# Final residual phase of the graph network kernel: the residual shift moves from the Vector engine to GpSimd, which runs it skewed against the output scatter

A Trainium2 kernel in raw Bass, reviewed for correctness before it was run.

## The reference

~~~python
import numpy as np
import jax
import jax.numpy as jnp
def _softmax(x, axis=-1):
    return jax.nn.softmax(x, axis=axis)
def _gelu(x):
    return jax.nn.gelu(x, approximate=True)
def _silu(x):
    return jax.nn.silu(x)
def _sigmoid(x):
    return jax.nn.sigmoid(x)
def _layernorm(x, axis=-1, eps=1e-05):
    m = jnp.mean(x, axis=axis, keepdims=True)
    v = jnp.var(x, axis=axis, keepdims=True)
    return (x - m) / jnp.sqrt(v + eps)
def _scatter_add(tgt, idx, src, axis=0):
    return tgt.at[idx].add(src)
def _segment_sum(src, seg, n):
    return jax.ops.segment_sum(src, seg, n)
kernel_name = 'mk_gnn_resnorm_d1_gnn_r32_0cc6e7'
def setup_inputs(seed: int=0):
    np.random.seed(seed)
    _w = jnp.asarray
    def _rec_inputs():
        import jax
        import jax.numpy as jnp
        _gk = jax.random.key(seed)
        x = -0.000202 + 1 * jax.random.normal(jax.random.fold_in(_gk, 1), (50000, 128), jnp.float32)
        src = jax.random.randint(jax.random.fold_in(_gk, 2), (50000,), 0, 50000, jnp.int32)
        dst = jnp.minimum((50000 * jax.random.uniform(jax.random.fold_in(_gk, 3), (50000,)) ** 2.0).astype(jnp.int32), 49999)
        _o = jnp.argsort(dst, stable=True)
        src = src[_o]
        dst = dst[_o]
        return (x, src, dst)
    x, src, dst = _rec_inputs()
    def _L0_gnn_setup():
        import jax, jax.numpy as jnp
        import numpy as np
        N = 50000
        E = 18750
        C = 128
        M = 128
        D = 4
        EPS = 1e-05
        SLOPE = 0.2
        def _lrelu(x):
            return jnp.where(x >= 0, x, SLOPE * x)
        def _layernorm(x, g, b):
            mu = jnp.mean(x, axis=-1, keepdims=True)
            var = jnp.var(x, axis=-1, keepdims=True)
            return (x - mu) * jax.lax.rsqrt(var + EPS) * g + b
        key = jax.random.key(seed)
        ks = jax.random.split(key, 18)
        s = 0.02
        inp = {'x': jax.random.normal(ks[0], (N, C), jnp.float32), 'edge_index': jax.random.randint(ks[1], (2, E), 0, N, dtype=jnp.int32), 'eW1': jax.random.normal(ks[2], (D, 2 * C, M), jnp.float32) * s, 'eb1': jnp.zeros((D, M), jnp.float32), 'eW2': jax.random.normal(ks[3], (D, M, M), jnp.float32) * s, 'eb2': jnp.zeros((D, M), jnp.float32), 'eW3': jax.random.normal(ks[4], (D, M, M), jnp.float32) * s, 'eg': jnp.ones((D, M), jnp.float32), 'ebt': jnp.zeros((D, M), jnp.float32), 'nW1': jax.random.normal(ks[5], (D, C + M, C), jnp.float32) * s, 'nb1': jnp.zeros((D, C), jnp.float32), 'nW2': jax.random.normal(ks[6], (D, C, C), jnp.float32) * s, 'nb2': jnp.zeros((D, C), jnp.float32), 'nW3': jax.random.normal(ks[7], (D, C, C), jnp.float32) * s, 'ng': jnp.ones((D, C), jnp.float32), 'nbt': jnp.zeros((D, C), jnp.float32)}
        return inp
    _L0_gnn_all = _L0_gnn_setup()
    _L0_gnn_in = {k: v for k, v in _L0_gnn_all.items() if k in ('eW1', 'eb1', 'eW2', 'eb2', 'eW3', 'eg', 'ebt', 'nW1', 'nb1', 'nW2', 'nb2', 'nW3', 'ng', 'nbt')}
    del _L0_gnn_all
    return {'x': x, 'src': src, 'dst': dst, 'L0_gnn_eW1': _L0_gnn_in['eW1'], 'L0_gnn_eb1': _L0_gnn_in['eb1'], 'L0_gnn_eW2': _L0_gnn_in['eW2'], 'L0_gnn_eb2': _L0_gnn_in['eb2'], 'L0_gnn_eW3': _L0_gnn_in['eW3'], 'L0_gnn_eg': _L0_gnn_in['eg'], 'L0_gnn_ebt': _L0_gnn_in['ebt'], 'L0_gnn_nW1': _L0_gnn_in['nW1'], 'L0_gnn_nb1': _L0_gnn_in['nb1'], 'L0_gnn_nW2': _L0_gnn_in['nW2'], 'L0_gnn_nb2': _L0_gnn_in['nb2'], 'L0_gnn_nW3': _L0_gnn_in['nW3'], 'L0_gnn_ng': _L0_gnn_in['ng'], 'L0_gnn_nbt': _L0_gnn_in['nbt']}
def reference(x, src, dst, L0_gnn_eW1, L0_gnn_eb1, L0_gnn_eW2, L0_gnn_eb2, L0_gnn_eW3, L0_gnn_eg, L0_gnn_ebt, L0_gnn_nW1, L0_gnn_nb1, L0_gnn_nW2, L0_gnn_nb2, L0_gnn_nW3, L0_gnn_ng, L0_gnn_nbt):
    import jax
    import jax.numpy as jnp
    def _L0_gnn_ref(x, edge_index, eW1, eb1, eW2, eb2, eW3, eg, ebt, nW1, nb1, nW2, nb2, nW3, ng, nbt):
        import jax, jax.numpy as jnp
        import numpy as np
        N = 50000
        E = 18750
        C = 128
        M = 128
        D = 4
        EPS = 1e-05
        SLOPE = 0.2
        def _lrelu(x):
            return jnp.where(x >= 0, x, SLOPE * x)
        def _layernorm(x, g, b):
            mu = jnp.mean(x, axis=-1, keepdims=True)
            var = jnp.var(x, axis=-1, keepdims=True)
            return (x - mu) * jax.lax.rsqrt(var + EPS) * g + b
        src, dest = (edge_index[0], edge_index[1])
        depth = eW1.shape[0]
        n = x.shape[0]
        for i in range(depth):
            msg = jnp.concatenate((x[dest], x[src]), axis=-1)
            msg = _lrelu(msg @ eW1[i] + eb1[i])
            msg = _lrelu(msg @ eW2[i] + eb2[i])
            msg = _layernorm(msg @ eW3[i], eg[i], ebt[i])
            aggr = jax.ops.segment_sum(msg, dest, num_segments=n)
            h = jnp.concatenate((x, aggr), axis=-1)
            h = _lrelu(h @ nW1[i] + nb1[i])
            h = _lrelu(h @ nW2[i] + nb2[i])
            x = _layernorm(h @ nW3[i], ng[i], nbt[i])
        return x
    edge_index = jnp.stack([src, dst])
    x = _layernorm(x + _L0_gnn_ref(x, edge_index, L0_gnn_eW1, L0_gnn_eb1, L0_gnn_eW2, L0_gnn_eb2, L0_gnn_eW3, L0_gnn_eg, L0_gnn_ebt, L0_gnn_nW1, L0_gnn_nb1, L0_gnn_nW2, L0_gnn_nb2, L0_gnn_nW3, L0_gnn_ng, L0_gnn_nbt), axis=-1)
    return x
_drawn_inputs = setup_inputs
def setup_inputs(seed=0):
    import zlib
    import numpy as np
    out = dict(_drawn_inputs(seed))
    spreads = {'L0_gnn_eb1': (0.0, 0.1),
     'L0_gnn_eb2': (0.0, 0.1),
     'L0_gnn_eg': (1.0, 0.2),
     'L0_gnn_ebt': (0.0, 0.29),
     'L0_gnn_nb1': (0.0, 0.1),
     'L0_gnn_nb2': (0.0, 0.1),
     'L0_gnn_ng': (1.0, 0.2),
     'L0_gnn_nbt': (0.0, 0.1)}
    factors = {}
    for name, (base, spread) in spreads.items():
        noise = np.random.default_rng([zlib.crc32(name.encode()), seed]).standard_normal(out[name].shape)
        drawn = base * np.exp(spread * noise) if base else spread * noise
        out[name] = jnp.asarray(drawn.astype(out[name].dtype))
    for name, factor in factors.items():
        out[name] = (out[name] * factor).astype(out[name].dtype)
    return out
~~~

## The kernel before

This version passed the check below.

Parts that the change does not touch are left out, as marked.

~~~python
from contextlib import ExitStack
import concourse.bass as bass
from concourse import mybir
from concourse.alu_op_type import AluOpType as ALU
ACT = mybir.ActivationFunctionType
F32 = mybir.dt.float32
BF16 = mybir.dt.bfloat16
F16 = mybir.dt.float16
I32 = mybir.dt.int32
AX = mybir.AxisListType
P = 128
TILES = 4
GROUP = P * TILES
GROUP_BITS = 9
SLOTS = 2
EPS = 1e-5
SLOPE = 0.2
DMA = 16
EB1, EB2, NB1, NB2, XG, XB = range(6)
VECS = 8
POOL_CONSTS, DVE_CONSTS = 11, 8
EW1_DST, EW1_SRC, EW2, EW3, NW1_X, NW1_AGG, NW2, NW3 = range(8)
def done(k):
    return k + 1 + SLOTS
def prev(k):
    return k + SLOTS
def free(k):
    return k + 1
def over(rounds, size=DMA):
    return (rounds + 1) * size
def skewed(eng, groups, stages):
    deepest = max(lag for lag, _ in stages)
    pairs = groups // SLOTS
    def steps(i, always):
        for u in range(SLOTS):
            for lag, fn in stages:
                if always or 0 <= i * SLOTS + u - lag < groups:
                    fn(i + (u - lag) // SLOTS, (u - lag) % SLOTS)
    first = -(-deepest // SLOTS)
    assert first < pairs
    for i in range(first):
        steps(i, False)
    with eng.Fori(first, pairs) as i:
        steps(i, True)
    for i in range(pairs, pairs + first):
        steps(i, False)
def gnn_kernel(nc, x, src, dst, eW1, eb1, eW2, eb2, eW3, eg, ebt, nW1, nb1, nW2, nb2, nW3, ng, nbt, out):
    N, C = x.shape
    E = src.shape[0]
    L = eW2.shape[0]
    assert L >= 3
    assert C == P and GROUP == 1 << GROUP_BITS
    GE = -(-E // (SLOTS * GROUP)) * SLOTS
    GN = -(-N // (SLOTS * GROUP)) * SLOTS
    EP, NP = GE * GROUP, GN * GROUP
    PAIRS_E, PAIRS_N = GE // SLOTS, GN // SLOTS
    NT = GE * TILES
    PADS = max(EP - E, 1)
    assert GE <= P and GN <= P and EP <= NP and NP > N
    LAST_ROWS = N - (GN - 1) * GROUP
    assert 0 < LAST_ROWS and LAST_ROWS % TILES == 0
    LAST_P = LAST_ROWS // TILES
    CHUNKS = next(c for c in range(6, NT + 1) if NT % c == 0)
    CW, CT = EP // CHUNKS, NT // CHUNKS
    def scratch(name, shape, dt):
        return nc.dram_tensor(name, shape, dt, kind="Internal").ap()
    x_perm = scratch("x_perm", [NP, C], F32)
    x_state = scratch("x_state", [NP, C], F32)
    aggT = scratch("aggT", [P, NP], F32)
    dst_sorted = scratch("dst_sorted", [EP + 2, 1], I32)
    src_sorted = scratch("src_sorted", [EP + 2, 1], I32)
    rel_dram = scratch("rel_dram", [GE, GROUP], BF16)
    base_dram = scratch("base_dram", [GE, TILES], I32)
    number_dram = scratch("number_dram", [NP, 1], I32)
    old_dram = scratch("old_dram", [NP, 1], I32)
    x_in_groups = x[0:(GN - 1) * GROUP, :].rearrange("(g p t) c -> g p (t c)", p=P, t=TILES)
    x_in_last = x[(GN - 1) * GROUP:N, :].rearrange("(p t) c -> p (t c)", t=TILES)
    with ExitStack() as ctx:
        def sb(name, shape, dt=F32):
            return ctx.enter_context(nc.sbuf_tensor(name, shape, dt))
        def sem(name):
            return ctx.enter_context(nc.semaphore(name))
# ... lines 83 to 103 left out
        W = sb("W", [P, 8, C])
# ... lines 105 to 153 left out
        bank = [ctx.enter_context(nc.psum_tensor(f"bank{b}", [P, GROUP], F32)) for b in range(8)]
# ... lines 155 to 244 left out
        PER = SLOTS * GROUP // NT
# ... lines 246 to 267 left out
        def _(sp):
# ... lines 269 to 317 left out
            sp.wait_ge(s_reld, DMA)
            sp.dma_start(rel_all[:, :], rel_dram.rearrange("(a g) f -> a (g f)", a=1).to_broadcast([P, EP])).then_inc(s_rela, DMA)
            sp.wait_ge(s_num, 7)
            sp.dma_start(number_dram.rearrange("(g f) o -> g (f o)", f=GROUP), number_i[0:GN, :]).then_inc(s_numd, DMA)
            def x_load(i, first=False, last=False):
                for u in range(SLOTS):
                    if not first:
# ... lines 325 to 335 left out
            sp.wait_ge(s_azero, DMA)
            def layer(l, state, last=False):
                sp.wait_ge(n_h3P, l * GN + SLOTS)
                for k, w in ((EW2, eW2), (EW3, eW3), (NW2, nW2), (NW3, nW3)):
# ... lines 340 to 342 left out
                for rows_of, v in ((msg_gain, eg), (msg_shift, ebt)):
                    sp.dma_start(rows_of[:, :], v[bass.ds(l, 1), :].to_broadcast([P, C])).then_inc(s_wload, DMA)
                for u in range(SLOTS):
                    sp.wait_ge(p_put[u], PAIRS_N * (TILES * DMA))
                for u in range(SLOTS):
                    sp.wait_ge(s_st[u], over(l * PAIRS_N))
                sp.sem_inc(passed["sp"], 1)
                def load_windows(i, u):
# ... lines 351 to 353 left out
                    for t in range(TILES):
                        base = sp.value_load(base_row[0:1, bass.ds(g * TILES + t, 1)], min_val=0, max_val=EP - P)
                        sp.dma_start(win_rows[:, u, t, :], state[bass.ds(base, P), :]).then_inc(s_win[u], DMA)
                skewed(sp, GE, [(0, load_windows)])
                sp.wait_ge(s_agg, over((l + 1) * GE + 1))
# ... lines 359 to 373 left out
                def load_residual(i, u):
                    g = i * SLOTS + u
                    sp.wait_ge(f_y, free(g))
                    sp.dma_start(slot(win_rows, u), group_of(perm_groups, g)).then_inc(f_r[u], DMA)
                skewed(sp, GN, [(0, load_nodes), (1, load_sums), (4, load_residual) if last else (6, store_nodes)])
            new_groups = x_state.rearrange("(g p t) c -> g p (t c)", p=P, t=TILES)
# ... lines 380 to 383 left out
            for u in range(SLOTS):
                sp.wait_ge(v_put[u], PAIRS_N * (TILES * DMA))
            sp.dma_start(num_idx[:, :, :], old_dram.rearrange("(g p t) o -> p g (t o)", p=P, t=TILES)).then_inc(v_table, DMA)
            layer(L - 1, x_state, last=True)
        @block.gpsimd
        def _(pool):
# ... lines 390 to 410 left out
            with pool.If(is_unsorted != 0):
                pool.wait_ge(q_rank, 1)
                with pool.Fori(0, NT) as j:
# ... lines 414 to 417 left out
                    pool.sem_inc(passed["pool"], 1)
                    nc.gpsimd.indirect_dma_start(dst_sorted, bass.IndirectOffsetOnAxis(st_rank, 0), st_dst, None).then_inc(q_put, DMA)
                    nc.gpsimd.indirect_dma_start(src_sorted, bass.IndirectOffsetOnAxis(st_rank, 0), st_src, None).then_inc(q_put, DMA)
                    pool.wait_ge(q_put, (j + 1) * (2 * DMA))
                    pool.sem_inc(passed["pool"], 1)
            with pool.Else():
                pool.nop()
            pool.wait_ge(s_numi, 1)
            def renumber_rows(i, u, first=False):
                g = i * SLOTS + u
                if not first:
# ... lines 429 to 434 left out
                for t in range(TILES):
                    nc.gpsimd.indirect_dma_start(x_perm, bass.IndirectOffsetOnAxis(gather_idx[:, u, t:t + 1], 0), x_rows[:, u, t, :], None).then_inc(p_put[u], DMA)
            for u in range(SLOTS):
                renumber_rows(0, u, first=True)
# ... lines 439 to 441 left out
            for u in range(SLOTS):
                pool.wait_ge(p_put[u], PAIRS_N * (TILES * DMA))
            def gather_sources(layer, state):
                def gather(i, u):
# ... lines 446 to 452 left out
                    for t in range(TILES):
                        nc.gpsimd.indirect_dma_start(src_rows[:, u, t, :], None, state, bass.IndirectOffsetOnAxis(gather_idx[:, u, t:t + 1], 0)).then_inc(s_src[u], DMA)
                with pool.Fori(0, PAIRS_E) as i:
                    for u in range(SLOTS):
# ... lines 457 to 461 left out
            def fetch_numbers(i, u):
# ... lines 463 to 468 left out
                for t in range(TILES):
                    nc.gpsimd.indirect_dma_start(new_idx[:, u, t:t + 1], None, number_dram, bass.IndirectOffsetOnAxis(gather_idx[:, u, t:t + 1], 0)).then_inc(m_got[u], DMA)
            def keep_numbers(i, u):
                g = i * SLOTS + u
# ... lines 473 to 478 left out
            def later_layer(l):
                for u in range(SLOTS):
                    pool.wait_ge(s_st[u], over(l * PAIRS_N))
                pool.sem_inc(passed["pool"], 1)
                gather_sources(l, x_state)
            later_layer(1)
            for u in range(SLOTS):
                pool.wait_ge(s_src[u], 2 * PAIRS_E * (TILES * DMA))
            def scatter_ids(i, u, first=False):
                g = i * SLOTS + u
                if not first:
                    pool.wait_ge(v_put[u], i * (TILES * DMA))
                    pool.sem_inc(passed["pool"], 1)
                    nc.gpsimd.tensor_scalar(node_ids[:, u, :], node_ids[:, u, :], float(SLOTS * GROUP), None, ALU.add).then_inc(v_ids, 1)
                nc.gpsimd.tensor_copy(gather_idx[:, u, :], num_idx[:, bass.ds(g, 1), :].rearrange("p a t -> p (a t)")).then_inc(v_stage, 1)
                pool.wait_ge(v_stage, g + 1)
                if not first:
                    pool.wait_ge(v_ids, g + (1 - SLOTS))
                pool.sem_inc(passed["pool"], 1)
                for t in range(TILES):
                    nc.gpsimd.indirect_dma_start(old_dram, bass.IndirectOffsetOnAxis(gather_idx[:, u, t:t + 1], 0), node_ids[:, u, t:t + 1], None).then_inc(v_put[u], DMA)
            for u in range(SLOTS):
                scatter_ids(0, u, first=True)
            with pool.Fori(1, PAIRS_N) as i:
                for u in range(SLOTS):
                    scatter_ids(i, u)
            for u in range(SLOTS):
                pool.wait_ge(v_put[u], PAIRS_N * (TILES * DMA))
            with pool.Fori(2, L) as l:
                later_layer(l)
            pool.wait_ge(v_table, DMA)
            for u in range(SLOTS):
                pool.wait_ge(s_src[u], L * PAIRS_E * (TILES * DMA))
            def scatter_out(i, u, first=False):
                g = i * SLOTS + u
                if not first:
                    pool.wait_ge(f_put[u], i * (TILES * DMA))
                    pool.sem_inc(f_out, 1)
                nc.gpsimd.tensor_copy(gather_idx[:, u, :], num_idx[:, bass.ds(g, 1), :].rearrange("p a t -> p (a t)")).then_inc(f_idx, 1)
                pool.wait_ge(f_idx, g + 1)
                pool.wait_ge(f_new, done(g))
                pool.sem_inc(passed["pool"], 1)
                for t in range(TILES):
                    nc.gpsimd.indirect_dma_start(out, bass.IndirectOffsetOnAxis(gather_idx[:, u, t:t + 1], 0), new_rows[:, u, t, :], None,
                                                 bounds_check=N - 1, oob_is_err=False).then_inc(f_put[u], DMA)
            pool.sem_inc(f_out, SLOTS)
            for u in range(SLOTS):
                scatter_out(0, u, first=True)
            with pool.Fori(1, PAIRS_N) as i:
                for u in range(SLOTS):
                    scatter_out(i, u)
            for u in range(SLOTS):
                pool.wait_ge(f_put[u], PAIRS_N * (TILES * DMA))
        @block.tensor
        def _(pe):
            for s in (e_srcP, e_dstP, e_h1P, e_h2P, e_h3P, e_sumP, n_xP, n_h1P, n_h2P, n_h3P):
                pe.sem_inc(s, SLOTS)
            pe.wait_ge(s_const, POOL_CONSTS)
            pe.wait_ge(s_cst2, DVE_CONSTS)
            pe.wait_ge(s_dis, 2)
            nc.tensor.matmul(bank[0][0:1, 0:1], disorder[0:GE, :], ones[0:GE, 0:1], start=True, stop=True).then_inc(s_dsum, 1)
            pe.wait_ge(s_vload, 7 * DMA)
            nc.tensor.transpose(bank[1][:, 0:L * VECS], vec_rows[:, :], ident[0:L * VECS, 0:L * VECS]).then_inc(s_vT, 1)
            def columns(b, rows_of, n, signal, step):
                for t in range(TILES):
                    part = rows_of[0:n, t * P:(t + 1) * P] if step == 1 else rows_of[0:n, t:GROUP:TILES]
                    mm = nc.tensor.transpose(bank[b][:, t * n:(t + 1) * n], part, ident[0:n, 0:n])
                mm.then_inc(signal, 1)
            for n, (b, r) in enumerate(((2, g_hi), (3, g_lo), (4, g_src))):
                pe.wait_ge(s_colr, n + 1)
                columns(b, r, GE, s_colP, 1)
            pe.wait_ge(s_run, 3)
            nc.tensor.matmul(bank[5][0:GE, 0:1], after[0:GE, 0:GE], row_sum[0:GE, 0:1], start=True, stop=True).then_inc(s_offP, 1)
            nc.tensor.matmul(bank[6][:, :], zeros_b[:, 0:P], zeros_b[:, :], start=True, stop=False, skip_group_check=True)
            pe.sem_inc(h_P, SLOTS)
            with pe.Fori(0, PAIRS_E) as i:
                for u in range(SLOTS):
                    pe.wait_ge(h_lo, i * SLOTS + u + 1)
                    for t in range(TILES):
                        mm = nc.tensor.matmul(bank[6][:, :], mask_hi[u][:, t, :], mask_lo[u][:, t, :], start=False, stop=False, skip_group_check=True)
                    mm.then_inc(h_P, 1)
            nc.tensor.matmul(bank[6][:, :], zeros_b[:, 0:P], zeros_b[:, :], start=False, stop=True, skip_group_check=True).then_inc(h_all, 1)
            pe.wait_ge(s_rel, 2)
            columns(7, g_rel, GE, s_relP, 1)
            pe.wait_ge(s_node, 3)
            nc.tensor.matmul(bank[0][0:GN, 1:2], after[0:GN, 0:GN], row_sum[0:GN, 1:2], start=True, stop=True)
            nc.tensor.matmul(bank[0][0:GN, 2:3], ones[0:GN, 0:GN], row_sum[0:GN, 1:2], start=True, stop=True).then_inc(s_noffP, 1)
            pe.wait_ge(s_vall, 1)
            pe.wait_ge(s_num, 6)
# ... lines 568 to 574 left out
            with pe.Fori(0, L) as l:
# ... lines 576 to 592 left out
                def eh1_product(i, u):
# ... lines 594 to 597 left out
                    pe.wait_ge(e_dstT, done(k))
                    nc.tensor.matmul(bank[B_H1][:, :], W[:, EW1_DST, :], dstT[:, u, :], start=False, stop=True).then_inc(e_h1P, 1)
                def eh2_product(i, u):
                    k = edge(i, u)
                    pe.wait_ge(e_h1, done(k))
                    pe.wait_ge(e_h2b, prev(k))
                    nc.tensor.matmul(bank[B_H2][:, :], W[:, EW2, :], eh1[:, u, :], start=True, stop=True).then_inc(e_h2P, 1)
                def eh3_product(i, u):
                    k = edge(i, u)
# ... lines 607 to 627 left out
                def x_turn(i, u):
                    k = node(i, u)
                    pe.wait_ge(s_x[u], (l * PAIRS_N + i + 1) * DMA)
                    pe.wait_ge(n_xT, prev(k))
                    turn(bank[B_SRC], x_rows, u, n_xP)
                def nh1_product(i, u):
# ... lines 634 to 636 left out
                    nc.tensor.matmul(bank[B_H1][:, :], W[:, NW1_X, :], xT[:, u, :], start=True, stop=False)
                    pe.wait_ge(s_a[u], (l * PAIRS_N + i + 1) * DMA)
                    nc.tensor.matmul(bank[B_H1][:, :].rearrange("c (t p) -> c t p", t=TILES), W[:, NW1_AGG, :], aT[:, u, :].rearrange("c (p t) -> c t p", t=TILES), start=False, stop=True).then_inc(n_h1P, 1)
                def nh2_product(i, u):
                    k = node(i, u)
                    pe.wait_ge(n_h1, done(k))
                    pe.wait_ge(n_h2b, prev(k))
                    nc.tensor.matmul(bank[B_H2][:, :], W[:, NW2, :], nh1[:, u, :], start=True, stop=True).then_inc(n_h2P, 1)
                def nh3_product(i, u):
                    k = node(i, u)
# ... lines 647 to 653 left out
        def _(act):
# ... lines 655 to 657 left out
            act.wait_ge(s_rela, DMA)
            nc.scalar.dma_start(aggT.rearrange("p (r c) -> p r c", c=C), zeros[:, None, :].to_broadcast([P, NP // C, C])).then_inc(s_azero, DMA)
            act.wait_ge(s_cst2, DVE_CONSTS)
            act.wait_ge(s_azero, DMA)
            act.wait_ge(s_rows, 3)
            def layer(l, last=False):
                act.wait_ge(s_wts, l + 1)
                act.sem_inc(passed["act"], 1)
# ... lines 666 to 740 left out
                def f_deviate(i, u):
                    g = i * SLOTS + u
                    act.wait_ge(f_mv, done(g))
                    act.wait_ge(f_new, free(g))
                    nc.scalar.activation(frs[:, u, :], fmv[:, u, :, 1], ACT.Sqrt, bias=eps_col[:, :]).then_inc(f_sd, 1)
                def f_norm(i, u):
                    g = i * SLOTS + u
                    act.wait_ge(f_ms, done(g))
                    act.wait_ge(f_out, free(g))
                    for t in range(TILES):
# ... lines 751 to 759 left out
        def rank_edges(dve):
# ... lines 761 to 769 left out
            for c in range(CHUNKS):
                lo, hi = c * CT, (c + 1) * CT
                dve.wait_ge(q_chunk, (c + 1) * DMA)
                dve.wait_ge(q_used, c)
                nc.vector.tensor_copy(chunk_f, chunk_i).then_inc(q_conv, 1)
                dve.wait_ge(q_conv, c + 1)
                if c:
                    with dve.Fori(0, lo) as j:
                        count(c, j)
                with dve.Fori(lo, hi) as j:
                    at = bass.ds((j - lo) * P, P)
                    count(c, j)
                    nc.vector.tensor_scalar(equal, chunk_f[:, at], dcol_f[:, bass.ds(j, 1)], None, ALU.is_equal).then_inc(q_step, 1)
                    dve.wait_ge(q_step, (j - lo) * 3 + (steps + 1))
                    nc.vector.tensor_tensor(equal_junk, equal, below[:, :], ALU.mult).then_inc(q_step, 1)
                    dve.wait_ge(q_step, (j - lo) * 3 + (steps + 2))
                    nc.vector.reduce_sum(tie[:, bass.ds(j, 1)], equal_junk, AX.X)
                    nc.vector.tensor_scalar(chunk_f[:, at], chunk_f[:, at], -0.5, None, ALU.add).then_inc(q_step, 1)
                    dve.wait_ge(q_step, (j - lo) * 3 + (steps + 3))
                    dve.sem_inc(passed["dve"], 1)
                steps += 3 * CT
                if hi < NT:
                    with dve.Fori(hi, NT) as j:
                        count(c, j)
                dve.wait_ge(q_count, (c + 1) * NT + 1)
                nc.vector.memset(equal, 0.0).then_inc(q_used, 1)
            dve.wait_ge(q_used, CHUNKS)
            nc.vector.tensor_scalar(rank_f, tie, 1.0, None, ALU.add).then_inc(q_step, 1)
            for c in range(CHUNKS):
                dve.wait_ge(q_step, steps + 1 + c)
                nc.vector.tensor_tensor(rank_f, rank_f, less(c), ALU.add).then_inc(q_step, 1)
            dve.wait_ge(q_step, steps + 1 + CHUNKS)
            nc.vector.tensor_copy(rank_i, rank_f).then_inc(q_rank, 1)
        @block.vector
        def _(dve):
            for s in (e_spread, e_h1, e_h2, e_ss, e_rs, e_gain, e_msg, e_coll, e_sum, n_h1, n_h2, n_ss, n_rs, n_new,
                      f_sh, f_y, f_bn, f_mv, f_rs, f_ms):
                dve.sem_inc(s, SLOTS)
            nc.vector.memset(vec_rows[:, :], 1.0).then_inc(s_vrow, 1)
            nc.vector.memset(ones[:, :], 1.0).then_inc(s_cst2, 1)
            nc.vector.memset(zeros_b[:, :], 0.0).then_inc(s_cst2, 1)
            nc.vector.memset(eps_col[:, :], EPS).then_inc(s_cst2, 1)
            nc.vector.memset(sums[:, :, :], 0.0).then_inc(s_cst2, 1)
            dve.wait_ge(s_const, POOL_CONSTS)
            nc.vector.tensor_copy(count_h[:, :], count_i[:, :]).then_inc(s_cst2, 1)
            nc.vector.tensor_copy(count_f[:, :], count_i[:, 0:P]).then_inc(s_cst2, 1)
            nc.vector.tensor_copy(part_col[:, :], part_i[:, :]).then_inc(s_cst2, 1)
            nc.vector.tensor_scalar(group_col[:, :], part_i[:, :], float(GROUP), None, ALU.mult).then_inc(s_cst2, 1)
            dve.wait_ge(s_check, 2 * DMA)
            nc.vector.tensor_tensor(g_start[0:GE, :], e_now[0:GE, :], e_prev[0:GE, :], ALU.is_lt).then_inc(s_dis, 1)
            dve.wait_ge(s_dis, 1)
            nc.vector.reduce_max(disorder[0:GE, :], g_start[0:GE, :], AX.X).then_inc(s_dis, 1)
            dve.wait_ge(s_dsum, 1)
            nc.vector.tensor_scalar(unsorted[0:1, 0:1], bank[0][0:1, 0:1], 1.0, None, ALU.min).then_inc(s_flag, 1)
            dve.wait_ge(s_flag, 1)
            is_unsorted = dve.value_load(unsorted[0:1, 0:1], min_val=0, max_val=1)
            with dve.If(is_unsorted != 0):
                rank_edges(dve)
            with dve.Else():
                dve.nop()
            dve.wait_ge(s_edges, 3 * DMA)
            nc.vector.tensor_scalar(g_hi_i[0:GE, :], e_now[0:GE, :], GROUP_BITS, None, ALU.arith_shift_right).then_inc(s_run, 1)
            nc.vector.tensor_scalar(g_lo_i[0:GE, :], e_now[0:GE, :], GROUP - 1, None, ALU.bitwise_and).then_inc(s_run, 1)
            dve.wait_ge(s_run, 2)
            nc.vector.tensor_copy(g_hi[0:GE, :], g_hi_i[0:GE, :]).then_inc(s_colr, 1)
            nc.vector.tensor_copy(g_lo[0:GE, :], g_lo_i[0:GE, :]).then_inc(s_colr, 1)
            nc.vector.tensor_copy(g_src[0:GE, :], e_src[0:GE, :]).then_inc(s_colr, 1)
            nc.vector.tensor_tensor(g_start[0:GE, :], e_now[0:GE, :], e_prev[0:GE, :], ALU.not_equal).then_inc(s_node, 1)
            dve.wait_ge(s_node, 1)
            nc.vector.tensor_tensor_scan(g_run[0:GE, :], ones[0:GE, 0:1].to_broadcast([GE, GROUP]), g_start[0:GE, :], 0.0, ALU.mult, ALU.add).then_inc(s_rel, 1)
            dve.wait_ge(s_rel, 1)
            nc.vector.tensor_copy(row_sum[0:GE, 0:1], g_run[0:GE, GROUP - 1:GROUP]).then_inc(s_run, 1)
# ... lines 842 to 845 left out
            dve.wait_ge(s_offP, 1)
            nc.vector.tensor_scalar(g_num[0:GE, :], g_run[0:GE, :], bank[5][0:GE, 0:1], -1.0, ALU.add, ALU.add).then_inc(s_tmp, 1)
            dve.wait_ge(s_tmp, 1)
            num_t = g_num[0:GE, :].rearrange("g (t f) -> g t f", t=TILES)
            nc.vector.tensor_tensor(g_rel[0:GE, :].rearrange("g (t f) -> g t f", t=TILES), num_t, num_t[:, :, 0:1].to_broadcast([GE, TILES, P]), ALU.subtract).then_inc(s_rel, 1)
            nc.vector.tensor_copy(base_i[0:GE, :], g_num[0:GE, 0:GROUP:P]).then_inc(s_rel, 1)
            dve.wait_ge(s_rel, 3)
# ... lines 853 to 863 left out
            dve.wait_ge(h_all, 1)
            nc.vector.tensor_scalar(n_has[0:GN, :], bank[6][0:GN, :], 1.0, None, ALU.min).then_inc(s_tmp, 1)
            dve.wait_ge(s_tmp, 2)
            nc.vector.tensor_tensor_scan(n_run[0:GN, :], ones[0:GN, 0:1].to_broadcast([GN, GROUP]), n_has[0:GN, :], 0.0, ALU.mult, ALU.add).then_inc(s_node, 1)
            dve.wait_ge(s_node, 2)
            nc.vector.tensor_copy(row_sum[0:GN, 1:2], n_run[0:GN, GROUP - 1:GROUP]).then_inc(s_node, 1)
            dve.wait_ge(s_noffP, 1)
            nc.vector.scalar_tensor_tensor(n_b[0:GN, :], n_run[0:GN, :], bank[0][0:GN, 1:2], n_has[0:GN, :], ALU.add, ALU.subtract).then_inc(s_num, 1)
            nc.vector.tensor_scalar(n_a[0:GN, :], count_i[0:GN, :], bank[0][0:GN, 2:3], group_col[0:GN, :], ALU.add, ALU.add).then_inc(s_num, 1)
            dve.wait_ge(s_num, 2)
            nc.vector.tensor_tensor(n_a[0:GN, :], n_a[0:GN, :], n_b[0:GN, :], ALU.subtract).then_inc(s_num, 1)
# ... lines 875 to 878 left out
            dve.wait_ge(s_num, 5)
            nc.vector.tensor_tensor(n_number[0:GN, :], n_a[0:GN, :], n_b[0:GN, :], ALU.add).then_inc(s_num, 1)
            dve.wait_ge(s_num, 6)
            nc.vector.tensor_copy(number_i[0:GN, :], n_number[0:GN, :]).then_inc(s_num, 1)
# ... lines 883 to 885 left out
            base_g = base_f.rearrange("a (g t) -> a g t", t=TILES)
            nc.vector.tensor_tensor(off_row[0:1, :].rearrange("a (g t) -> a g t", t=TILES), base_g, base_g[:, :, 0:1].to_broadcast([1, GE, TILES]), ALU.subtract).then_inc(s_rows, 1)
            nc.vector.memset(step_row[0:1, 0:1], GROUP).then_inc(s_rows, 1)
            nc.vector.tensor_tensor(step_row[0:1, 1:GE], base_g[:, 1:GE, 0], base_g[:, 0:GE - 1, 0], ALU.subtract).then_inc(s_rows, 1)
# ... lines 890 to 896 left out
            nc.vector.tensor_copy(num_idx[:, :, :].rearrange("p g t -> p t g"), bank[1][:, 0:TILES * GN].rearrange("p (t g) -> p t g", t=TILES)).then_inc(s_numi, 1)
            dve.wait_ge(p_put[SLOTS - 1], (PAIRS_N - 1) * TILES * DMA)
            nc.vector.memset(x_rows[:, SLOTS - 1, :, :], 0.0).then_inc(p_clear, 1)
            dve.wait_ge(s_rela, DMA)
            dve.wait_ge(s_relc, 1)
            dve.wait_ge(s_gb, 2 * DMA)
            def layer(l, last=False):
                dve.wait_ge(s_wload, (l + 1) * (8 * DMA))
# ... lines 905 to 908 left out
                dve.wait_ge(s_wmean, l * 4 + 3)
                nc.vector.tensor_scalar(w3_mean[:, :], w3_mean[:, :], 1.0 / C, None, ALU.mult).then_inc(s_wmean, 1)
                dve.wait_ge(s_wmean, l * 4 + 4)
                nc.vector.tensor_scalar(W3c[:, 0, :], W[:, EW3, :], w3_mean[:, 0:1], None, ALU.subtract)
                nc.vector.tensor_scalar(W3c[:, 1, :], W[:, NW3, :], w3_mean[:, 1:2], None, ALU.subtract).then_inc(s_wts, 1)
                dve.wait_ge(s_wts, l + 1)
                dve.sem_inc(passed["dve"], 1)
                def edge(i, u):
                    return (l * PAIRS_E + i) * SLOTS + u
                def make_spread(i, u):
                    k = edge(i, u)
                    dve.wait_ge(e_dstP, free(k))
                    nc.vector.tensor_scalar(spread[:, u, :], rel_all[:, bass.ds((i * SLOTS + u) * GROUP, GROUP)], part_col[:, :], None, ALU.is_equal).then_inc(e_spread, 1)
                def make_collect(i, u):
                    k = edge(i, u)
                    dve.wait_ge(e_sumP, free(k))
                    at = rel_cols[:, bass.ds((i * SLOTS + u) * TILES, TILES)]
                    nc.vector.tensor_tensor(collect[:, u, :, :], count_f[:, None, :].to_broadcast([P, TILES, P]), at[:, :, None].to_broadcast([P, TILES, P]), ALU.is_equal).then_inc(e_coll, 1)
                def eh1_slope(i, u):
                    k = edge(i, u)
                    dve.wait_ge(e_h1b, done(k))
                    nc.vector.scalar_tensor_tensor(eh1[:, u, :], eh1[:, u, :], SLOPE, eh1[:, u, :], ALU.mult, ALU.max).then_inc(e_h1, 1)
                def eh2_slope(i, u):
                    k = edge(i, u)
                    dve.wait_ge(e_h2b, done(k))
                    nc.vector.scalar_tensor_tensor(eh2[:, u, :], eh2[:, u, :], SLOPE, eh2[:, u, :], ALU.mult, ALU.max).then_inc(e_h2, 1)
                def e_square_sum(i, u):
                    k = edge(i, u)
# ... lines 937 to 939 left out
                def e_gained(i, u):
                    k = edge(i, u)
                    dve.wait_ge(e_sumP, free(k))
                    dve.wait_ge(e_sq, done(k))
                    nc.vector.tensor_tensor(msg[:, u, :, :], bank[B_H3 + u][:, :].rearrange("p (t c) -> p t c", t=TILES), msg_gain[:, None, :].to_broadcast([P, TILES, C]), ALU.mult).then_inc(e_gain, 1)
                def e_message(i, u):
                    k = edge(i, u)
# ... lines 947 to 953 left out
                def carry(i, u):
# ... lines 955 to 957 left out
                    dve.wait_ge(e_sum, prev(k))
                    nc.vector.tensor_tensor(sums[:, u, 0:1], sums[:, u, 0:1], sums[:, 1 - u, bass.ds(step, 1)], ALU.add).then_inc(e_sum, 1)
                skewed(dve, GE, [(0, make_spread), (5, make_collect), (3, eh1_slope), (4, eh2_slope), (5, e_square_sum),
                                 (5, e_gained), (6, carry), (5, e_message)])
                def node(i, u):
                    return (l * PAIRS_N + i) * SLOTS + u
                def nh1_slope(i, u):
                    k = node(i, u)
                    dve.wait_ge(n_h1b, done(k))
                    nc.vector.scalar_tensor_tensor(nh1[:, u, :], nh1[:, u, :], SLOPE, nh1[:, u, :], ALU.mult, ALU.max).then_inc(n_h1, 1)
                def nh2_slope(i, u):
                    k = node(i, u)
                    dve.wait_ge(n_h2b, done(k))
                    nc.vector.scalar_tensor_tensor(nh2[:, u, :], nh2[:, u, :], SLOPE, nh2[:, u, :], ALU.mult, ALU.max).then_inc(n_h2, 1)
                def n_square_sum(i, u):
                    k = node(i, u)
                    dve.wait_ge(n_sq, done(k))
                    dve.wait_ge(n_sd, free(k))
                    nc.vector.reduce_sum(nss[:, u, :], nsq[:, u, :, :], AX.X).then_inc(n_ss, 1)
                def n_rows(i, u):
                    k = node(i, u)
                    dve.wait_ge(n_sd, done(k))
                    nc.vector.reciprocal(nrs[:, u, :], nrs[:, u, :]).then_inc(n_rs, 1)
                    dve.wait_ge(n_rs, done(k))
                    dve.wait_ge(s_st[u], over(l * PAIRS_N + i))
                    nc.vector.tensor_tensor(new_rows[:, u, :, :], bank[B_H3 + u][:, :].rearrange("p (t c) -> p t c", t=TILES),
                                            nrs[:, u, :, None].to_broadcast([P, TILES, C]), ALU.mult).then_inc(n_new, 1)
                def gained_rows(i, u):
                    k = node(i, u)
                    g = i * SLOTS + u
                    dve.wait_ge(n_sd, done(k))
                    nc.vector.reciprocal(nrs[:, u, :], nrs[:, u, :]).then_inc(n_rs, 1)
                    dve.wait_ge(n_rs, done(k))
                    dve.wait_ge(f_new, free(g))
                    for t in range(TILES):
                        op = nc.vector.scalar_tensor_tensor(src_rows[:, u, t, :], bank[B_H3 + u][:, t * P:(t + 1) * P], nrs[:, u, t:t + 1], out_gain[:, :], ALU.mult, ALU.mult)
                    op.then_inc(n_new, 1)
                def f_sum(i, u):
                    k = node(i, u)
                    g = i * SLOTS + u
                    dve.wait_ge(f_r[u], (i + 1) * DMA)
                    nc.vector.tensor_tensor(win_rows[:, u, :, :], win_rows[:, u, :, :], out_shift[:, None, :].to_broadcast([P, TILES, C]), ALU.add).then_inc(f_sh, 1)
                    dve.wait_ge(n_new, done(k))
                    dve.wait_ge(f_sh, done(g))
                    nc.vector.tensor_tensor(src_rows[:, u, :, :], src_rows[:, u, :, :], win_rows[:, u, :, :], ALU.add).then_inc(f_y, 1)
                    dve.wait_ge(f_y, done(g))
                    for t in range(TILES):
                        op = nc.vector.bn_stats(fstat[:, u, t, :], src_rows[:, u, t, :])
                    op.then_inc(f_bn, 1)
                    dve.wait_ge(f_bn, done(g))
                    dve.wait_ge(f_sd, free(g))
                    dve.sem_inc(passed["dve"], 1)
                    for t in range(TILES):
                        op = nc.vector.bn_aggr(fmv[:, u, t, :], fstat[:, u, t, :])
                    op.then_inc(f_mv, 1)
                def f_shifts(i, u):
                    g = i * SLOTS + u
                    dve.wait_ge(f_sd, done(g))
                    nc.vector.reciprocal(frs[:, u, :], frs[:, u, :]).then_inc(f_rs, 1)
                    dve.wait_ge(f_rs, done(g))
                    nc.vector.scalar_tensor_tensor(fshift[:, u, :], fmv[:, u, :, 0], -1.0, frs[:, u, :], ALU.mult, ALU.mult).then_inc(f_ms, 1)
                if last:
                    skewed(dve, GN, [(3, nh1_slope), (4, nh2_slope), (5, n_square_sum), (6, f_shifts), (5, gained_rows), (5, f_sum)])
                else:
                    skewed(dve, GN, [(3, nh1_slope), (4, nh2_slope), (5, n_square_sum), (5, n_rows)])
            with dve.Fori(0, L - 1) as l:
                layer(l)
            layer(L - 1, last=True)
_INS = ["x", "src", "dst"] + [f"L0_gnn_{n}" for n in ("eW1", "eb1", "eW2", "eb2", "eW3", "eg", "ebt", "nW1", "nb1", "nW2", "nb2", "nW3", "ng", "nbt")]
def kernel(**inputs):
    import numpy as np
    import concourse.bacc as bacc
    from concourse.bass_utils import run_bass_kernel_spmd
    nc = bacc.Bacc("TRN2", target_bir_lowering=False, num_devices=1)
    arrays, args = {}, []
    for name in _INS:
        a = np.ascontiguousarray(inputs[name])
        arrays[f"in_{name}"] = a
        args.append(nc.dram_tensor(f"in_{name}", a.shape, mybir.dt.from_np(a.dtype), kind="ExternalInput").ap())
    out = nc.dram_tensor("out_0", inputs["x"].shape, F32, kind="ExternalOutput").ap()
# ... lines 1038 to 1041 left out
~~~

## The change

In the last layer the Vector engine is the busiest engine, and one of its per-group steps only adds the broadcast `out_shift` to the residual rows in `win_rows`. The change gives that add to GpSimd, which at that point only scatters finished rows to `out`. GpSimd runs `shift_residual` two groups ahead of `scatter_out` through the `skewed` helper. The helper gains an `apart` argument so that the first scatter of each slot, which has no earlier DMA to wait for, stays in the unrolled prologue.

~~~diff
--- before.py
+++ after.py
@@ -27,23 +27,23 @@
 def free(k):
     return k + 1
 def over(rounds, size=DMA):
     return (rounds + 1) * size
-def skewed(eng, groups, stages):
+def skewed(eng, groups, stages, apart=0):
     deepest = max(lag for lag, _ in stages)
     pairs = groups // SLOTS
     def steps(i, always):
         for u in range(SLOTS):
             for lag, fn in stages:
                 if always or 0 <= i * SLOTS + u - lag < groups:
                     fn(i + (u - lag) // SLOTS, (u - lag) % SLOTS)
-    first = -(-deepest // SLOTS)
+    first = max(-(-deepest // SLOTS), apart)
     assert first < pairs
     for i in range(first):
         steps(i, False)
     with eng.Fori(first, pairs) as i:
         steps(i, True)
-    for i in range(pairs, pairs + first):
+    for i in range(pairs, pairs - (-deepest // SLOTS)):
         steps(i, False)
 def gnn_kernel(nc, x, src, dst, eW1, eb1, eW2, eb2, eW3, eg, ebt, nW1, nb1, nW2, nb2, nW3, ng, nbt, out):
     N, C = x.shape
     E = src.shape[0]
@@ -508,11 +508,15 @@
                 later_layer(l)
             pool.wait_ge(v_table, DMA)
             for u in range(SLOTS):
                 pool.wait_ge(s_src[u], L * PAIRS_E * (TILES * DMA))
-            def scatter_out(i, u, first=False):
+            def shift_residual(i, u):
+                pool.wait_ge(f_r[u], (i + 1) * DMA)
+                pool.sem_inc(passed["pool"], 1)
+                nc.gpsimd.tensor_tensor(win_rows[:, u, :, :], win_rows[:, u, :, :], out_shift[:, None, :].to_broadcast([P, TILES, C]), ALU.add).then_inc(f_sh, 1)
+            def scatter_out(i, u):
                 g = i * SLOTS + u
-                if not first:
+                if not (isinstance(i, int) and i == 0):
                     pool.wait_ge(f_put[u], i * (TILES * DMA))
                     pool.sem_inc(f_out, 1)
                 nc.gpsimd.tensor_copy(gather_idx[:, u, :], num_idx[:, bass.ds(g, 1), :].rearrange("p a t -> p (a t)")).then_inc(f_idx, 1)
                 pool.wait_ge(f_idx, g + 1)
@@ -521,13 +525,11 @@
                 for t in range(TILES):
                     nc.gpsimd.indirect_dma_start(out, bass.IndirectOffsetOnAxis(gather_idx[:, u, t:t + 1], 0), new_rows[:, u, t, :], None,
                                                  bounds_check=N - 1, oob_is_err=False).then_inc(f_put[u], DMA)
             pool.sem_inc(f_out, SLOTS)
-            for u in range(SLOTS):
-                scatter_out(0, u, first=True)
-            with pool.Fori(1, PAIRS_N) as i:
-                for u in range(SLOTS):
-                    scatter_out(i, u)
+            pool.sem_inc(f_sh, SLOTS)
+            pool.wait_ge(s_gb, 2 * DMA)
+            skewed(pool, GN, [(2, scatter_out), (0, shift_residual)], apart=2)
             for u in range(SLOTS):
                 pool.wait_ge(f_put[u], PAIRS_N * (TILES * DMA))
         @block.tensor
         def _(pe):
@@ -802,9 +804,9 @@
             nc.vector.tensor_copy(rank_i, rank_f).then_inc(q_rank, 1)
         @block.vector
         def _(dve):
             for s in (e_spread, e_h1, e_h2, e_ss, e_rs, e_gain, e_msg, e_coll, e_sum, n_h1, n_h2, n_ss, n_rs, n_new,
-                      f_sh, f_y, f_bn, f_mv, f_rs, f_ms):
+                      f_y, f_bn, f_mv, f_rs, f_ms):
                 dve.sem_inc(s, SLOTS)
             nc.vector.memset(vec_rows[:, :], 1.0).then_inc(s_vrow, 1)
             nc.vector.memset(ones[:, :], 1.0).then_inc(s_cst2, 1)
             nc.vector.memset(zeros_b[:, :], 0.0).then_inc(s_cst2, 1)
@@ -994,10 +996,8 @@
                     op.then_inc(n_new, 1)
                 def f_sum(i, u):
                     k = node(i, u)
                     g = i * SLOTS + u
-                    dve.wait_ge(f_r[u], (i + 1) * DMA)
-                    nc.vector.tensor_tensor(win_rows[:, u, :, :], win_rows[:, u, :, :], out_shift[:, None, :].to_broadcast([P, TILES, C]), ALU.add).then_inc(f_sh, 1)
                     dve.wait_ge(n_new, done(k))
                     dve.wait_ge(f_sh, done(g))
                     nc.vector.tensor_tensor(src_rows[:, u, :, :], src_rows[:, u, :, :], win_rows[:, u, :, :], ALU.add).then_inc(f_y, 1)
                     dve.wait_ge(f_y, done(g))
~~~

## The check

The check is the build for the chip, then a run in the instruction-level simulator with its race detector on. The run must end, and the outputs must be finite and agree with the reference within bounds. The ways it can end:

A. it passes
B. a data race: two accesses to the same memory (SBUF, PSUM or DRAM) that nothing orders, a PSUM bank conflict among them
C. a semaphore race: a wait that different increments can meet, or an increment or clear that is not ordered with a wait and can change what the wait sees
D. deadlock or hang: instructions wait on each other for ever, whether the build finds the cycle, the simulator stops, or the run times out
E. NaN or inf turns up in an output or on the way
F. wrong values: finite, but they differ from the reference by more than the check allows
G. a read of memory that was never written or still holds another tile's data, or an access out of bounds
H. the build refuses the kernel: no space, an operand or instruction that the hardware rules do not allow, or a check of the builder such as low-precision accumulation
I. the chip stops the program with an error

## The review, before the run

Sizes: N = E = 50000 and GROUP = 512, so GN = 98 and PAIRS_N = 49.

**`skewed`.** For existing callers `apart=0`, so `first` keeps its value. The epilogue bound `pairs - (-deepest // SLOTS)` adds 3 for lags 5 and 6, and 0 for lag 0, as before. For GpSimd, `deepest=2` and `apart=2` give:
- Trip 0: shift(0), shift(1).
- Trip 1: scatter(0), shift(2), scatter(1), shift(3).
- `Fori(2, 49)`: `scatter_out(i-1, u)`, then `shift_residual(i, u)`.
- One epilogue trip, i = 49, with scatter only (groups 96 and 97).

That is 98 shifts and 98 scatters, each once. Only trip 1 passes Python int 0 to `scatter_out`, so `isinstance(i, int) and i == 0` selects the same two calls that `first=True` did. Register trips start at pair 1 and wait for `f_put[u]` at 64, which is correct.

**`f_sh`.** GpSimd is now its only producer: `pool.sem_inc(f_sh, SLOTS)`, then one increment per shift. The Vector preset is removed, so there is no double preset. `dve.wait_ge(f_sh, done(g))` needs g+3, which is 2 plus shifts 0..g. Increments come from one engine in order.

**`win_rows`.**
- SP writes it after `f_y >= free(g)`, which means f_sum(g-2) is complete.
- GpSimd updates it after `f_r[u] >= (i+1)*DMA`, and the Vector engine reads it after `f_sh`.
- The next load into the slot is ordered through `f_y`, so dropping the Vector wait on `f_r` loses nothing.
- The next increment of `f_r[u]` also follows the GpSimd wait along the same chain, so no later load can satisfy that wait early.

**`out_shift`.** GpSimd waits for `s_gb` at `2 * DMA`, the same wait the Vector engine uses before its layers. The load itself is in omitted lines.

**`gather_idx`, `new_rows`, `f_out`, `f_idx`.** `scatter_out` keeps its waits. `f_idx` still counts one per scatter in group order. `f_out` still gives ACT 2 plus one per scatter from group 2 on.

**Deadlock.** This deserves the least trust, because one in-order queue now holds two pipeline stages. There are two new edges.

1. shift(j) sits behind scatter(j-2), which needs f_norm(j-2).
   - f_norm(j-2) needs f_shifts(j-2), at Vector step j+4.
   - f_sum(j), which needs shift(j), is at step j+5.
   - The old code already had `gained_rows(j)` wait for `f_new >= j+1`, which is f_norm(j-2), ahead of f_sum(j). The new edge therefore does not ask for a different ACT order.

2. scatter(g), which releases `f_out` for f_norm(g), sits behind shift(g+1).
   - shift(g+1) needs load_residual(g+1) at SP step g+5. That load needs `f_y >= g+2`, which is f_sum(g-1).
   - It also follows the node load for g+5, whose slots are freed by PE work on group g+3.
   - f_norm(g) already needs f_shifts(g) at Vector step g+6. That comes after nh1_slope(g+3) in the same step, hence after PE's nh1_product(g+3).
   - Nothing on this path needs f_norm(g), so no cycle forms.

At the start, shifts 0 and 1 precede any scatter, and ACT has two presets of `f_out`. At the end all shifts are done before the last two scatters.

**Hardware rules.** The add has SBUF operands only, which GpSimd can reach. The output is `[P, 4, 128]` with a zero-step broadcast input, as on the Vector engine. `win_rows` is loaded by a plain SP DMA from fp32 DRAM, so it is fp32. The skill's GPSIMD Engine Reference warns that consecutive GpSimd instructions do not order the cores. Here shift and index copy touch different buffers, and both updates of one slot are separated by the `f_r` chain.

**Indices and numerics.** `num_idx` is indexed with g up to 95 in the loop and 97 in the epilogue, within 98. The order of the additions is unchanged. The port shared with the Vector engine costs only time.

Chances: A 0.90, B 0.02, C 0.02, D 0.03, E 0.00, F 0.01, G 0.01, H 0.01, I 0.00.
Forecast: A

## The result

The version passed the check.

## Which parts matter

Each of these was run through the same check:

- the change without its part at lines 806 to 999 (from `f_sh, f_y, f_bn, f_mv, f_rs, f_ms):`) of the kernel before: failed with a data race ("RaceCondition: Single-core race (core 0) / READ(win_rows) without proper synchronization with prior op WRITE(win_rows) which is Pool instruction #3644, but this READ is only synchronized with Pool instructions through #3639. / Prior Instruction I-1733 :  PL TensorTensor out=[dt.float32@win_rows_set:[[1024, 128], [1, 512]]] in=[dt.float32@win_rows_set:[[1024, 128], [1, 512]], dt.float32@out_shift_set:[[128, 128], [0, 4], [1, 128]]] op=AluOpType.add  update:S[f_shifted]++1")

## Why

The change passed. Its main risk is the handover of one in-place add on `win_rows` from the Vector engine to GpSimd.

**The chain around `win_rows`.** In this phase each slot goes through four steps, and each is tied to the next:
- SP issues `load_residual` after `sp.wait_ge(f_y, free(g))`, so f_sum(g-2), the last reader of that slot, has finished.
- GpSimd adds after `pool.wait_ge(f_r[u], (i + 1) * DMA)`.
- The Vector engine reads after `dve.wait_ge(f_sh, done(g))`.
- It then increments `f_y`, which releases the next load.

With `f_sh` between them, the Vector engine no longer needs its own wait on `f_r`. The next load into a slot comes only after the GpSimd wait has passed, so it cannot satisfy that wait early.

**The count on `f_sh`.** `done(g)` is g + 3. GpSimd presets 2 and adds one per shift in group order, so the wait is met exactly when shifts 0..g are complete. This needs one producer and one preset, so the Vector preset and the Vector add both had to go.

The run with the part at lines 806 to 999 left out supports this, though it kept both at once and does not separate them. There the Vector engine kept its preset and its own add, while GpSimd had both as well. The preset total was then 4, so `f_sh >= 3` and `f_sh >= 4`, the waits for groups 0 and 1, could be met by the presets alone. The Vector engine's own add waited only for `f_r`, so nothing ordered it against the GpSimd add. The run failed with a race: a read of `win_rows` not ordered after the Pool TensorTensor that writes it and increments `f_shifted`. The message does not print the reading instruction or its engine, so it does not say which read was caught; the two Vector reads in `f_sum` are the likely candidates.

**The first scatters.** `scatter_out` skips the `f_put` wait and `pool.sem_inc(f_out, 1)` only when `i` is the Python int 0. The scatter lag is 2, so without `apart=2` the loop would start at trip 1 and call `scatter_out` for pair 0 with a loop value. The wait would then be for 0 and pass at once. `f_out` would gain 2 before the first scatters had finished reading `new_rows`, and `act.wait_ge(f_out, free(g))` for groups 2 and 3 (counts 3 and 4) would be met too soon. Not run.

With `apart=2`, pair 0 is scattered in the unrolled trip 1 and the loop begins with pair 1 and a wait for 64. There are 49 pairs, so 98 shifts and 98 scatters are issued, each once.

The new epilogue bound matters less. With `pairs + first`, GpSimd would get a second epilogue trip in which every stage fails the range test, so it would emit nothing. Not run.

**Progress.** In GpSimd code order, scatter(j-2) stands before shift(j) and shift(g+1) before scatter(g).
- Shift(j) can be held by scatter(j-2) waiting for `f_new`, which needs f_norm(j-2). On the Vector engine, gained_rows(j) stands before f_sum(j), the consumer of shift(j), and already waits for that norm through `f_new >= j + 1`.
- Scatter(g) can be held by shift(g+1), which waits for a residual load that needs f_sum(g-1). That f_sum does not need scatter(g).

The run ended, so no cycle occurred.

**What is not settled.** Parts of the SP, PE and ACT bodies are left out. `apart`, the `s_gb` wait and the stage order were not varied in any run.

## On a chip

The pass gives no chip timing. The skill's SBUF page says that a Vector instruction with two SBUF inputs and a GpSimd instruction that reads SBUF contend for a shared port, and that the later one blocks completely, so whether moving the add saves time is open. Nothing shown gives a chip run of this kernel.

## The review in hindsight

The forecast was right. The deciding step was "GpSimd is now its only producer", followed by "The Vector preset is removed, so there is no double preset". The run with the Vector part left out broke just that arrangement and raced on `win_rows`. The companion step, "dropping the Vector wait on `f_r` loses nothing", names only the chain through `f_y`, which orders the next load; what covers the dropped wait is the Vector wait on `f_sh`, since GpSimd adds only after its own wait on `f_r`.

The review also counted the trips and saw that only trip 1 passes the int 0 to `scatter_out`. It did not work out what `apart=2` prevents: an early release of `f_out` by the first two scatters.

In the deadlock part, "whose slots are freed by PE work on group g+3" is stated as fact although the load it concerns stands in left-out lines. The run bore out the conclusion, but that sentence should have been marked as an assumption.

## What to carry to other kernels

When an operation moves to another engine, move everything that belongs to its semaphore with it: the preset, the increment and the waits on its inputs. Then check that the old engine keeps no leftover preset, increment or copy of the operation, and drops an input wait only where another wait of its own covers it. In the run that left the preset and the copy of the add on the Vector engine, the result was a data race on the buffer. For the consumer, recount the wait as preset plus completed producers, and confirm that its remaining wait covers the ones that were dropped.
